# A change to a kernel

A Trainium2 kernel in Tile for eight cores. Each change is traced through the code before it is run; then its result is given, and at the end why.

## The inputs

From the reference program:

~~~python
kernel_name = 'mk_decoder_postln_d1_seqx_r8_6158b8'
~~~

The reference program's inputs, by name, type and shape, before any split over the cores:

~~~text
x: bfloat16 [32, 64, 128]
ctx_1024: bfloat16 [32, 64, 128]
L0_attn_in_proj_w: bfloat16 [384, 128]
L0_attn_in_proj_b: bfloat16 [384]
L0_attn_out_proj_w: bfloat16 [128, 128]
L0_attn_out_proj_b: bfloat16 [128]
L0_xattn_Wq: bfloat16 [128, 128]
L0_xattn_bq: bfloat16 [128]
L0_xattn_Wk: bfloat16 [128, 128]
L0_xattn_bk: bfloat16 [128]
L0_xattn_Wv: bfloat16 [128, 128]
L0_xattn_bv: bfloat16 [128]
L0_xattn_Wo: bfloat16 [128, 128]
L0_xattn_bo: bfloat16 [128]
L0_ffn_sW1: bfloat16 [1, 128, 512]
L0_ffn_sb1: bfloat16 [1, 512]
L0_ffn_sW2: bfloat16 [1, 512, 128]
L0_ffn_sb2: bfloat16 [1, 128]
L0_ffn_rW1: bfloat16 [15, 128, 256]
L0_ffn_rb1: bfloat16 [15, 256]
L0_ffn_rW2: bfloat16 [15, 256, 128]
L0_ffn_rb2: bfloat16 [15, 128]
L0_ffn_gW: bfloat16 [128, 15]
L0_ffn_gb: bfloat16 [15]
~~~

## The kernel

This version passes the check below.

~~~python
from concourse import mybir
import numpy as np
import ml_dtypes
AF = mybir.ActivationFunctionType
ALU = mybir.AluOpType
AX = mybir.AxisListType
BF = mybir.dt.bfloat16
F32 = mybir.dt.float32
EPS = 1e-5
def input_shard_spec():
    ax = ("core_a", "core_b", "hbm")
    return {"x": (None, ax, None), "ctx_1024": (ax, None, None)}
def _consts():
    p = np.arange(128)
    ident = np.eye(128)
    maskq = ((p[:, None] % 32) // 8 == np.arange(4)[None, :]).astype(np.float64)
    sel = np.zeros((128, 8, 32))
    for g in range(4):
        for b in range(8):
            sel[32 * g + b, b, :] = -1.0
    res = np.eye(128)
    res[0:127, 127] = -1.0
    res[127, :] = 0.0
    parts = [ident, maskq, -ident, sel.reshape(128, 256), res, 2.0 * res]
    return np.concatenate(parts, axis=1).astype(ml_dtypes.bfloat16)
def kernel(tc, ins, outs):
    with tc.manual_schedule():
        _body(tc, ins, outs)
def _body(tc, ins, outs):
    nc = tc.nc
    out = outs[0]
    V, A, G, SP = nc.vector, nc.scalar, nc.gpsimd, nc.sync
    def mm(o, l, r, start=True, stop=True, tp=None):
        return nc.tensor.matmul(o, lhsT=l, rhs=r, start=start, stop=stop, skip_group_check=True, tile_position=tp)
    T = nc.tensor.transpose
    cd = nc.inline_tensor(_consts(), name="kconsts")
    with tc.sbuf_pool(name="sb", bufs=1) as pool, tc.psum_pool(name="ps", bufs=1) as pp:
        def sb(name, shape, dt=BF):
            return pool.tile(shape, dt, name=name)
        def ps(name, shape, bank, dt=F32):
            return pp.tile(shape, dt, name=name, offset=2048 * bank)
        xs = [sb(f"xs{t}", [128, 128]) for t in range(2)]
        xv = ins["x"].rearrange("s (t b) e -> t b s e", t=2)
        ct = sb("ct", [128, 516])
        ws = sb("ws", [128, 2, 128])
        wv = sb("wv", [128, 128])
        inb = sb("inb", [1, 384])
        cs = sb("cs", [128, 2, 128])
        wos = sb("wos", [128, 128])
        wx = sb("wx", [128, 2, 128])
        NW = 512 + 3840
        W = sb("W", [128, NW + 144])
        Wb = sb("Wb", [128, NW + 144])
        bxt = sb("bxt", [128, 4, 32])
        bv = sb("bv", [1, 128])
        wop = sb("wop", [128, 2, 8, 128])
        vxb = sb("vxb", [128, 2, 16, 2, 32])
        res = sb("res", [128, 2, 128])
        ob = sb("ob", [1, 128])
        rb2 = sb("rb2", [15, 128])
        w2s = sb("w2s", [128, 4, 128])
        w2r = sb("w2r", [128, 15, 2, 128])
        G.dma_start(out=xs[1][:], in_=xv[1])
        G.dma_start(out=inb[:], in_=ins["L0_attn_in_proj_b"][:].unsqueeze(0))
        wsv = ins["L0_attn_in_proj_w"].rearrange("(k p) i -> p k i", p=128)
        G.dma_start(out=bv[:], in_=ins["L0_xattn_bv"][:].unsqueeze(0))
        G.dma_start(out=ob[:], in_=ins["L0_attn_out_proj_b"][:].unsqueeze(0))
        G.dma_start(out=W[127:128, NW + 16:NW + 144], in_=ins["L0_xattn_bq"][:].unsqueeze(0))
        G.dma_start(out=Wb[127:128, NW + 16:NW + 144], in_=cd[127:128, 516:644])
        SP.dma_start(out=ct[:, 0:132], in_=cd[:, 0:132])
        A.dma_start(out=ws[:, 0:2], in_=wsv[:, 0:2])
        SP.dma_start(out=xs[0][:], in_=xv[0])
        A.preload_act_table_set("natural_log_exp_and_others")
        SP.dma_start(out=wv[:], in_=wsv[:, 2])
        SP.dma_start(out=cs[:], in_=ins["ctx_1024"].rearrange("n t e -> (n t) e").rearrange("(t p) e -> p t e", p=128))
        SP.dma_start(out=wos[:], in_=ins["L0_attn_out_proj_w"][:, :])
        SP.dma_start(out=ct[:, 132:516], in_=cd[:, 132:516])
        for i, k in ((1, "v"), (0, "k")):
            SP.dma_start(out=wx[:, i, :], in_=ins["L0_xattn_W" + k][:, :])
        SP.dma_start(out=W[0:127, NW + 16:NW + 144], in_=ins["L0_xattn_Wq"][0:127, :])
        SP.dma_start(out=Wb[0:127, NW + 16:NW + 144], in_=ins["L0_xattn_Wq"][127:128, :].to_broadcast([127, 128]))
        SP.dma_start(out=W[0:127, 0:512], in_=ins["L0_ffn_sW1"][0, 0:127, :])
        SP.dma_start(out=Wb[0:127, 0:512], in_=ins["L0_ffn_sW1"][0, 127:128, :].to_broadcast([127, 512]))
        def load_w1(e0, e1):
            c = slice(512 + 256 * e0, 512 + 256 * e1)
            n = e1 - e0
            SP.dma_start(out=W[0:127, c].rearrange("d (e f) -> d e f", e=n),
                         in_=ins["L0_ffn_rW1"][e0:e1, 0:127, :].rearrange("e d f -> d e f"))
            SP.dma_start(out=Wb[0:127, c].rearrange("d (e f) -> d e f", e=n),
                         in_=ins["L0_ffn_rW1"][e0:e1, 127:128, :].rearrange("e d f -> d e f").to_broadcast([127, n, 256]))
        load_w1(0, 7)
        SP.dma_start(out=W[0:127, NW:NW + 15], in_=ins["L0_ffn_gW"][0:127, :])
        SP.dma_start(out=Wb[0:127, NW:NW + 15], in_=ins["L0_ffn_gW"][127:128, :].to_broadcast([127, 15]))
        ones = sb("ones", [1, 256])
        V.memset(ones[:], 1.0)
        epst = sb("epst", [128, 1], F32)
        V.memset(epst[:], EPS)
        mhalf = sb("mhalf", [128, 1], F32)
        V.memset(mhalf[:], -0.5)
        nm = sb("nm", [128, 4, 32])
        V.memset(nm[:], 0.0)
        vX = sb("vX", [128, 2, 4, 4, 4, 9])
        V.memset(vX[:].rearrange("p a q h b c -> p (a q h b c)"), 0.0)
        yc1 = sb("yc1", [128, 2, 128])
        dr1 = sb("dr1", [128, 2, 128])
        x1s = sb("x1s", [128, 256])
        V.memset(x1s[96:128, :], 1.0)
        x2T = [sb(f"x2T{p}", [128, 128]) for p in range(2)]
        for p in range(2):
            V.memset(x2T[p][96:128, :], 1.0)
        V.memset(bxt[:], 0.0)
        wqp = sb("wqp", [128, 16, 32])
        G.memset(wqp[:], 0.0)
        for b4 in range(4):
            V.memset(vX[32 * b4:32 * b4 + 32, :, :, :, b4, 8:9].rearrange("p a q h c -> p (a q h) c"), 1.0)
        G.memset(wop[:], 0.0)
        V.memset(vxb[:], 0.0)
        G.dma_start(out=bxt[0:16, :, 0:8], in_=ins["L0_xattn_bk"].rearrange("(c d) -> c d", d=8).unsqueeze(1).to_broadcast([16, 4, 8]))
        def late_loads():
            G.dma_start(out=res[0:127], in_=cd[0:127, 516:772].rearrange("p (a c) -> p a c", a=2))
            G.dma_start(out=res[127:128, 0, :], in_=ins["L0_xattn_bo"][:].unsqueeze(0))
            G.dma_start(out=res[127:128, 1, :], in_=ins["L0_ffn_sb2"][:, :])
            wo2 = ins["L0_xattn_Wo"].rearrange("(g c d) e -> g d c e", g=2, c=8)
            for g in range(2):
                for n2 in range(2):
                    r = 64 * g + 32 * n2
                    G.dma_start(out=wop[r:r + 8, n2, :, :], in_=wo2[g])
            G.dma_start(out=W[127:128, NW:NW + 15], in_=ins["L0_ffn_gb"][:].unsqueeze(0))
            G.dma_start(out=W[127:128, 0:512], in_=ins["L0_ffn_sb1"][:, :])
            G.dma_start(out=W[127:128, 512:NW], in_=ins["L0_ffn_rb1"].rearrange("e f -> (e f)").unsqueeze(0))
            G.dma_start(out=rb2[:], in_=ins["L0_ffn_rb2"][:, :])
        def warm(n, bank):
            wt = ps(f"warm{len(warms)}", [128, 512], bank)
            warms.append(wt)
            for _ in range(n):
                mm(wt[:], ident, ct[:, 0:512])
        warms = []
        def fold(a, b):
            V.tensor_tensor(W[0:127, a:b], W[0:127, a:b], Wb[0:127, a:b], ALU.subtract)
        ident = ct[:, 0:128]
        maskq = ct[:, 128:132]
        negi = ct[:, 132:260]
        sel = ct[:, 260:516]
        xT = sb("xT", [128, 256])
        pwT = ps("pwT", [128, 2, 128], 5, BF)
        for k in range(2):
            T(pwT[:, k, :], ws[:, k, :], ident)
        for t in (1, 0):
            pxT = ps(f"pxT{t}", [128, 128], 4 if t == 0 else 2, BF)
            T(pxT[:], xs[t][:], ident)
            V.tensor_copy(xT[:, 128 * t:128 * t + 128], pxT[:])
        pQ = [ps(f"pQ{k}", [128, 256], 6 - 3 * k) for k in range(2)]
        for k in range(2):
            mm(pQ[k][:], inb[:, 0:128], ones[:], stop=False)
        maskf = sb("maskf", [128, 4], F32)
        V.tensor_copy(maskf[:], maskq)
        wT = sb("wT", [128, 3, 128])
        A.copy(wT[:, 0:2], pwT[:])
        pK = ps("pK", [128, 256], 7)
        pV = ps("pV", [128, 2, 128], 4)
        for t_, c in ((pQ[0], 0), (pQ[1], 0), (pK, 1)):
            mm(t_[:], wT[:, c, :], xT[:], start=(c == 1))
        pwV = ps("pwV", [128, 128], 5, BF)
        T(pwV[:], wv[:], ident)
        kT = sb("kT", [128, 8, 32])
        qbd = sb("qbd", [128, 8, 4, 32])
        pQv = [t_[:].rearrange("p (b s) -> p b s", b=8) for t_ in pQ]
        qv = V.tensor_tensor(qbd[:, :, 0:2].rearrange("p b h s -> p h b s"),
                             pQv[0].unsqueeze(1).to_broadcast([128, 2, 8, 32]),
                             maskq[:, 0:2].unsqueeze(2).unsqueeze(3).to_broadcast([128, 2, 8, 32]), ALU.mult)
        for h in (2, 3):
            qa = A.activation(qbd[:, :, h], pQv[1], AF.Copy, scale=maskf[:, h:h + 1])
            tc.declare_no_dep(qa.ins, qv.ins, reason="disjoint heads")
        V.tensor_copy(kT[:].rearrange("p b s -> p (b s)"), pK[:])
        V.tensor_copy(wT[:, 2], pwV[:])
        S1a = ps("S1a", [128, 4, 512], 0)
        for hq in range(4):
            r = slice(32 * hq, 32 * hq + 32)
            for b in range(8):
                mm(S1a[:, hq, 32 * b:32 * b + 32], qbd[r, b].rearrange("p h s -> p (h s)"), kT[r, b, :], tp=(32 * hq, 0))
        for bh in range(2):
            mm(pV[:, bh, :], ones[:, 0:128], inb[:, 256:384], start=(bh == 0), stop=False)
        for bh in range(2):
            mm(pV[:, bh, :], xT[:, 128 * bh:128 * bh + 128], wT[:, 2, :], start=False)
        for a in range(2):
            V.tensor_reduce(nm[:, 2 * a:2 * a + 2, 0:8],
                            S1a[:, 2 * a:2 * a + 2, 0:256].rearrange("p q (b k) -> p q b k", k=32), AX.X, ALU.max)
        pcT = ps("pcT", [128, 256], 7, BF)
        for t in range(2):
            T(pcT[:, 128 * t:128 * t + 128], cs[:, t, :], ident)
        cT = sb("cT", [128, 256])
        V.tensor_copy(cT[:], pcT[:])
        wop_perm = sb("wosp", [128, 4, 4, 8])
        V.tensor_copy(wop_perm[:], wos[:].rearrange("o (hq h d) -> o h hq d", hq=4, h=4))
        for b4 in range(4):
            r = slice(32 * b4, 32 * b4 + 32)
            A.copy(vX[r, :, :, :, b4, 0:8].rearrange("p a q h d -> p (a q h) d"), pV[r].rearrange("p a (g d) -> p (a g) d", d=8))
        pnT = ps("pnT", [128, 128], 5, BF)
        T(pnT[:], nm[:].rearrange("p q b -> p (q b)"), ident)
        nmT = sb("nmT", [128, 128])
        V.tensor_copy(nmT[:], pnT[:])
        S1b = S1a[:, :, 256:512]
        for hq in range(4):
            r = slice(32 * hq, 32 * hq + 32)
            for bh in range(2):
                for b4 in range(4):
                    b = 4 * bh + b4
                    mm(S1b[32 * b4:32 * b4 + 32, hq, 128 * bh:128 * bh + 128], kT[r, b, :],
                       qbd[r, b].rearrange("p h s -> p (h s)"), start=(bh == 0), stop=False, tp=(32 * hq, 32 * b4))
        pT = sb("pT", [128, 4, 256])
        for hq in range(4):
            r = slice(32 * hq, 32 * hq + 32)
            for bh in range(2):
                mm(S1b[:, hq, 128 * bh:128 * bh + 128], sel[r, 128 * bh:128 * bh + 128], nmT[r, :],
                   start=False, tp=(32 * hq, 0))
        poW = ps("poW", [128, 128], 5, BF)
        T(poW[:], wop_perm[:].rearrange("o h q d -> o (h q d)"), ident)
        owT = sb("owT", [128, 128])
        V.tensor_copy(owT[:], poW[:])
        pVr = ps("pVr", [128, 2, 128], 6)
        for p in range(2):
            mm(pVr[:, p, :], cT[:, 128 * p:128 * p + 128], wx[:, 1, :], start=(p == 0), stop=False)
            mm(pVr[:, p, :], ones[:, 0:128], bv[:], start=False)
        vr = sb("vr", [128, 2, 128])
        V.tensor_copy(vr[:], pVr[:])
        vd = nc.dram_tensor("vscratch", [256, 128], BF)
        SP.dma_start(out=vd[:, :].rearrange("(p t) e -> t p e", p=2), in_=vr[:])
        vd4 = vd[:, :].rearrange("(p n h r) (c d) -> p n r c h d", p=2, n=2, h=16, c=16)
        load_w1(7, 15)
        for p in range(2):
            for n2 in range(2):
                for r4 in range(4):
                    SP.dma_start(out=vxb[64 * n2 + r4:64 * n2 + 64:4, p, :, n2, 0:8], in_=vd4[p, n2, r4])
        SP.dma_start(out=w2s[:], in_=ins["L0_ffn_sW2"][0].rearrange("(p k) d -> p k d", k=4))
        SP.dma_start(out=w2r[:], in_=ins["L0_ffn_rW2"].rearrange("e (p j) d -> p e j d", j=2))
        for a in range(2):
            A.activation(pT[:, 2 * a:2 * a + 2, :], S1a[:, 2 * a:2 * a + 2, 256:512], AF.Exp, scale=8.0 ** -0.5)
        V.tensor_tensor(wqp[:, :, 0:8], W[:, NW + 16:NW + 144].rearrange("e (c d) -> e c d", d=8),
                        Wb[:, NW + 16:NW + 144].rearrange("e (c d) -> e c d", d=8), ALU.subtract)
        A1 = ps("A1", [128, 2, 4, 4, 9], 6)
        for hq in range(4):
            for bh in range(2):
                for h in range(4):
                    mm(A1[32 * h:32 * h + 32, bh, hq], pT[:, hq, 128 * bh + 32 * h:128 * bh + 32 * h + 32],
                       vX[:, bh, hq, h], tp=(0, 32 * h))
        pY = [ps(f"pY{t}", [128, 128], 4 + t) for t in range(2)]
        for t in range(2):
            mm(pY[t][:], xT[:, 128 * t:128 * t + 128], ident, stop=False)
            mm(pY[t][:], ones[:, 0:128], ob[:], start=False, stop=False)
        rc = sb("rc", [128, 2, 4, 4], F32)
        V.reciprocal(rc[:], A1[:, :, :, :, 8])
        om = sb("om", [128, 2, 4, 4, 8])
        oT = sb("oT", [128, 2, 128])
        for t in range(2):
            V.tensor_tensor(om[:, t].rearrange("p b q d -> p q b d"), A1[:, t, :, :, 0:8],
                            rc[:, t].unsqueeze(3).to_broadcast([128, 4, 4, 8]), ALU.mult)
        for t in range(2):
            V.transpose(oT[:, t, :], om[:, t].rearrange("p b q d -> p (b q d)"))
            mm(pY[t][:], oT[:, t, :], owT[:], start=False)
        def heads8(pt, wsrc, src, m=8, cr=range(16)):
            for c in cr:
                for j in range(4):
                    mm(pt[32 * j:32 * j + m, c, :], wsrc[:, m * c:m * c + m], src(j),
                       start=(m == 32 and c % 8 == 0), tp=(0, 32 * j))
        cTv = cT[:].rearrange("e (n hh j r) -> e n hh j r", n=4, hh=4, j=4)
        csrc = lambda j: cTv[:, :, :, j, :].rearrange("e n hh r -> e (n hh) r")
        pKx = ps("pKx", [128, 16, 64], 2)
        for k in range(2):
            mm(pKx[:, 8 * k:8 * k + 8, :], bxt[:].rearrange("c j d -> c (j d)"),
               ident[:, 8 * k:8 * k + 8].unsqueeze(2).to_broadcast([128, 8, 64]), stop=False)
        heads8(pKx, wx[:, 0], csrc, cr=range(12))
        st = sb("l1s", [128, 2, 6], F32)
        mv = sb("l1m", [128, 2, 2], F32)
        rs = sb("l1r", [128, 2], F32)
        for t in range(2):
            V.bn_stats(st[:, t, :], pY[t][:])
            V.bn_aggr(mv[:, t, :], st[:, t, :])
            A.activation(rs[:, t:t + 1], mv[:, t, 1:2], AF.Ln, bias=epst[:])
            A.activation(rs[:, t:t + 1], rs[:, t:t + 1], AF.Exp, scale=-0.5)
        x1sv = x1s[:].rearrange("e (s b) -> e b s", b=8)
        px1 = [ps(f"px1{t}", [128, 128], 7 * t) for t in range(2)]
        for t in range(2):
            V.tensor_scalar(yc1[:, t, :], pY[t][:], mv[:, t, 0:1], None, ALU.subtract)
        for t in range(2):
            V.tensor_scalar(dr1[:, t, :], ident, rs[:, t:t + 1], None, ALU.mult)
            mm(px1[t][:], yc1[:, t, :], dr1[:, t, :])
            cp = A.copy if t == 0 else V.tensor_copy
            cp(x1sv[0:127, 4 * t:4 * t + 4, :], px1[t][0:127].rearrange("e (b s) -> e b s", b=4))
        x1r = sb("x1r", [128, 8, 32])
        with tc.collective(replica_groups=[list(range(8))], shared_outs=[x1r[:]], sems=1) as cc:
            cc.remote_dma_broadcast_einops(x1r[:], x1s[:], remote_sem=cc.sems[0], rearrange="R p (S c) -> S p R c")
            late_loads()
            cc.wait_inc(cc.sems[0], 16, acquire=[x1r[:]])
        heads8(pKx, wx[:, 0], csrc, cr=range(12, 16))
        warm(3, 6)
        def pm(t):
            return t.rearrange("p c (g r) -> p c g r", r=4)
        kx = sb("kx", [128, 16, 16, 4])
        qx = sb("qx", [128, 16, 16, 4])
        A.copy(kx[:].rearrange("p g c r -> p c g r"), pm(pKx[:]))
        fold(0, 2304)
        x1tok = sb("x1tok", [128, 4, 8, 8])
        G.tensor_copy(x1tok[:], x1r[:].rearrange("e R (n b) -> e n R b", n=4))
        x1v = x1r[:].rearrange("e (hh jl) (n jh r) -> e hh jl n jh r", jl=2, n=4, jh=2)
        pQx = ps("pQx", [128, 16, 64], 4)
        heads8(pQx, wqp[:].rearrange("e c d -> e (c d)"),
               lambda j: x1v[:, :, j // 2, :, j % 2, :].rearrange("e hh n r -> e n hh r"), m=32)
        warm(1, 6)
        qd = qx[:].rearrange("p g c r -> p c g r")
        for g in range(2):
            qe = A.copy(qd[:, 0:8, 8 * g:8 * g + 8], pm(pQx[:])[:, 0:8, 8 * g:8 * g + 8])
            V.tensor_copy(qd[:, 8:16, 8 * g:8 * g + 8], pm(pQx[:])[:, 8:16, 8 * g:8 * g + 8])
        kxv = kx[:].rearrange("p (n hh) c r -> p n hh (c r)", n=4)
        qxv = qx[:].rearrange("p (n hh) c r -> p n hh (c r)", n=4)
        S2 = [ps(f"S2{p}", [128, 4, 512], 4 * p) for p in range(2)]
        S2v = [S2[p][:, :, 0:256].rearrange("p j (h t) -> p j h t", h=4) for p in range(2)]
        E = [sb(f"E{p}", [128, 4, 4, 64]) for p in range(2)]
        En = [sb(f"En{p}", [128, 4, 4, 64]) for p in range(2)]
        mx = sb("mx", [128, 2, 64])
        rcx = sb("rcx", [128, 2, 64])
        for p in range(2):
            if p == 1:
                warm(1, 6)
            for n2 in range(2):
                n = 2 * p + n2
                for hh in range(4):
                    for j in range(4):
                        r = slice(32 * j, 32 * j + 8)
                        mm(S2v[p][64 * n2:64 * n2 + 64, j, hh, :], kxv[r, n, hh], qxv[r, n, hh],
                           start=(hh == 0), stop=False, tp=(32 * j, 64 * n2))
        for p in range(2):
            V.tensor_reduce(mx[:, p, :], S2v[p].rearrange("p j h t -> p t j h"), AX.XY, ALU.max)
            for j in range(4):
                mm(S2v[p][:, j], negi, mx[:, p, :].unsqueeze(1).to_broadcast([128, 4, 64]), start=False)
            if p == 1:
                fold(2304, NW + 15)
            A.activation(E[p][:].rearrange("p j h t -> p j (h t)"), S2[p][:, :, 0:256], AF.Exp, scale=128.0 ** -0.5)
        for p in range(2):
            pD = ps(f"pD{p}", [128, 64], 4 * p)
            for i in range(16):
                mm(pD[:], ident, E[p][:, i // 4, i % 4, :], start=(i == 0), stop=(i == 15))
            with nc.allow_low_precision(reason="softmax weights are bf16"):
                V.reciprocal(rcx[:, p, :], pD[:])
            V.tensor_tensor(En[p][:], E[p][:], rcx[:, p, :].unsqueeze(1).unsqueeze(1).to_broadcast([128, 4, 4, 64]), ALU.mult)
        obx = sb("obx", [128, 2, 8, 16, 4])
        A2 = [[ps(f"A2{p}{k}", [128, 8, 32], 4 * p + 1 + k) for k in range(2)] for p in range(2)]
        py = [ps(f"py{p}", [128, 128], 4 * p + 3) for p in range(2)]
        for p in range(2):
            for h in range(16):
                for g in range(2):
                    mm(A2[p][h // 8][64 * g:64 * g + 64, h % 8, :], vxb[:, p, h].rearrange("q n d -> q (n d)"),
                       En[p][:, h % 4, h // 4, 32 * g:32 * g + 32], tp=(0, 64 * g))
            mm(py[p][:], x1tok[:, 2 * p:2 * p + 2].rearrange("e n R b -> e (n R b)"), res[:, 0, :], stop=False)
            for k, eng in ((0, A.copy), (1, V.tensor_copy if p else A.copy)):
                eng(obx[:, p, :, 8 * k:8 * k + 8].rearrange("q c h r -> q h c r"),
                    A2[p][k][:].rearrange("q h (c r) -> q h c r", c=8))
        mvs = {}
        yc2 = sb("yc2", [128, 2, 128])
        dr2 = sb("dr2", [128, 2, 128])
        def ln_stats(name, y, act=False):
            s_ = sb(name + "s", [128, 6], F32)
            m_ = sb(name + "m", [128, 2], F32)
            r_ = sb(name + "r", [128, 1], F32)
            V.bn_stats(s_[:], y)
            V.bn_aggr(m_[:], s_[:])
            if act:
                A.activation(r_[:], m_[:, 1:2], AF.Ln, bias=epst[:])
                A.activation(r_[:], r_[:], AF.Exp, scale=-0.5)
                mvs[name] = (m_, r_)
                return
            G.tensor_scalar(r_[:], m_[:, 1:2], EPS, None, ALU.add)
            G.tensor_tensor(r_[:], r_[:], mhalf[:], ALU.pow)
            mvs[name] = (m_, r_)
        def ln_apply(name, dst, y):
            m_, r_ = mvs[name]
            V.tensor_scalar(dst, y, m_[:, 0:1], r_[:], ALU.subtract, ALU.mult)
        for p in range(2):
            for c in range(8):
                for n2 in range(2):
                    mm(py[p][64 * n2:64 * n2 + 64, :], obx[:, p, c].rearrange("q h r -> q (h r)"), wop[:, n2, c, :],
                       start=False, tp=(0, 64 * n2))
            ln_stats(f"l2{p}", py[p][:], act=True)
            V.tensor_scalar(yc2[:, p, :], py[p][:], mvs[f"l2{p}"][0][:, 0:1], None, ALU.subtract)
        A.preload_act_table_set("gelu_and_others")
        warm(2, 4)
        def x2_finish(p):
            px2 = ps(f"px2{p}", [128, 128], 4 * p)
            V.tensor_scalar(dr2[:, p, :], ident, mvs[f"l2{p}"][1][:], None, ALU.mult)
            mm(px2[:], yc2[:, p, :], dr2[:, p, :])
            V.tensor_copy(x2T[p][0:127, :], px2[0:127, :])
        gate = sb("gate", [128, 2, 15], F32)
        gT = [sb(f"gT{p}", [15, 128]) for p in range(2)]
        pl = ps("pl", [128, 2, 16], 7)
        plv = pl[:, :, 0:15]
        def logits(p):
            mm(pl[:, p, 0:15], x2T[p][:], W[:, NW:NW + 15], start=(p == 0))
        rt = {n: sb("rt" + n, [128, 2, k], F32) for n, k in
              (("m8", 8), ("d", 15), ("th", 15), ("msk", 15), ("den", 15), ("ex", 15), ("sm", 1))}
        gbf = sb("gbf", [128, 2, 15])
        def router(p):
            m8, d, th, msk, den, ex, sm = (rt[n][:, p, :] for n in ("m8", "d", "th", "msk", "den", "ex", "sm"))
            lg = pl[:, p, 0:15]
            V.max(m8, lg)
            V.tensor_tensor(d, lg, m8[:, 0:1].to_broadcast([128, 15]), ALU.subtract)
            A.activation(th, d, AF.Tanh, scale=0.5)
            V.tensor_tensor(msk, lg, m8[:, 2:3].to_broadcast([128, 15]), ALU.is_ge)
            yield
            V.tensor_scalar(den, th, -1.0, 1.0, ALU.mult, ALU.add)
            V.reciprocal(den, den)
            yield
            V.scalar_tensor_tensor(ex, th, 1.0, den, ALU.add, ALU.mult)
            V.tensor_reduce(sm, ex, AX.X, ALU.add)
            V.tensor_tensor(ex, ex, msk, ALU.mult)
            yield
            V.reciprocal(sm, sm)
            V.tensor_tensor(gate[:, p, :], ex, sm.to_broadcast([128, 15]), ALU.mult)
            V.tensor_copy(gbf[:, p, :], gate[:, p, :])
            yield
        def gate_T(p):
            pg = ps(f"pg{p}", [128, 128], 4, BF)
            T(pg[0:15, :], gbf[:, p, :], ident)
            V.tensor_copy(gT[p][:], pg[0:15, :])
        w1sv = W[:, 0:512].rearrange("d (p k) -> d k p", k=4)
        w1rv = W[:, 512:NW].rearrange("d (e p j) -> d e j p", e=15, j=2)
        groups = [[("s", k) for k in range(4)] + [("r", e, j) for e in (0, 1) for j in (0, 1)]]
        for e0, e1 in ((2, 6), (6, 10), (10, 13), (13, 15)):
            groups.append([("r", e, j) for e in range(e0, e1) for j in (0, 1)])
        NG = len(groups)
        steps = [(p, g) for p in range(2) for g in range(NG)]
        hbs, ygs = {}, {}
        F = [None, None]
        def up(i):
            p, g = steps[i]
            grp = groups[g]
            H = ps(f"H{i}", [128, 8, 128], 2 * (i % 2))
            for k, ch in enumerate(grp):
                w = w1sv[:, ch[1], :] if ch[0] == "s" else w1rv[:, ch[1], ch[2], :]
                mm(H[:, k, :], w, x2T[p][:], start=(k % 4 == 0))
            hb = sb(f"hb{i}", [128, 8, 128])
            A.activation(hb[:, 0:len(grp), :], H[:, 0:len(grp), :], AF.Gelu)
            if i == len(steps) - 1:
                A.preload_act_table_set("natural_log_exp_and_others")
            hbs[i] = hb
        def down(i):
            p, g = steps[i]
            grp, hb = groups[g], hbs[i]
            exps = [(ch[1], k) for k, ch in enumerate(grp) if ch[0] == "r" and ch[2] == 0]
            ne = len(exps)
            Y = ps(f"Y{i}", [128, 4, 128], 6 + i % 2)
            for q, (e, k) in enumerate(exps):
                mm(Y[:, q, :], hb[:, k, :], w2r[:, e, 0, :], start=(q == 0), stop=False)
                mm(Y[:, q, :], hb[:, k + 1, :], w2r[:, e, 1, :], start=False)
            if g == 0:
                F[p] = ps(f"F{p}", [128, 128], 5 - p)
                mm(F[p][:], x2T[p][:], res[:, 1, :], start=True, stop=False)
                for k in range(4):
                    mm(F[p][:], hb[:, k, :], w2s[:, k, :], start=False, stop=False)
            yg = sb(f"yg{i}", [128, 4, 128])
            e0 = exps[0][0]
            V.tensor_tensor(yg[:, 0:ne, :], Y[:, 0:ne, :],
                            gate[:, p, e0:e0 + ne].unsqueeze(2).to_broadcast([128, ne, 128]), ALU.mult)
            if ne >= 2 and i < NS - 4 and g < NG - 1:
                h = ne // 2
                G.tensor_tensor(yg[:, 0:h, :], yg[:, 0:h, :], yg[:, ne - h:ne, :], ALU.add)
                ne = ne - h
            ygs[i] = (yg, ne)
        def acc(i):
            p, g = steps[i]
            yg, ne = ygs[i]
            for q in range(ne):
                mm(F[p][:], ident, yg[:, q, :], start=False)
            if g == 1:
                mm(F[p][:], gT[p][:], rb2[:], start=False)
        every = [sb(f"every{p}", [32, 8, 512]) for p in range(2)]
        ov = out.rearrange("(R p n) (u two) e -> p (n u) R (two e)", R=8, p=2, two=4)
        yo = [sb(f"yo{p}", [128, 128]) for p in range(2)]
        def finish(p):
            ln_apply(f"l3{p}", yo[p][:], F[p][:])
            with tc.collective(replica_groups=[list(range(8))], shared_outs=[every[p][:]], sems=1) as cc:
                cc.remote_dma_broadcast_einops(every[p][:], yo[p][:], remote_sem=cc.sems[0],
                                               repeat="R (p two) f -> S p R (two f)", sizes={"two": 4})
                cc.wait_inc(cc.sems[0], 16, acquire=[every[p][:]])
                SP.dma_start(out=ov[p], in_=every[p][:])
        NS = len(steps)
        x2_finish(0)
        warm(1, 2)
        logits(0)
        rg = [router(p) for p in range(2)]
        next(rg[0])
        up(0)
        x2_finish(1)
        for _ in rg[0]:
            pass
        logits(1)
        up(1)
        up(2)
        sched = {4: [0], 5: [1], 6: [2], 7: [3, 4], 8: [5], 9: [6], 10: [7], 11: [8, 9]}
        for i in range(2, NS + 2):
            if 2 < i < NS:
                up(i)
            if i == 7:
                gate_T(1)
            if i - 2 < NS:
                down(i - 2)
                next(rg[1], None)
            if i == 3:
                gate_T(0)
            for k in sched.get(i, ()):
                acc(k)
                if steps[k][1] == NG - 1:
                    ln_stats(f"l3{steps[k][0]}", F[steps[k][0]][:], act=(k == NS - 1))
            if i == 9:
                finish(0)
        finish(1)
~~~

## The check

Each version is built for the chip and then run in the instruction-level simulator with its race detector on. The run must end, and the outputs must be finite and agree with the reference within bounds. A version can fail by a data race, a semaphore race, a deadlock, NaN or inf, wrong values, a read of memory that it has not written, or a refusal by the build. The simulator fills memory that was never written with NaN and refuses most reads of bytes that still belong to an earlier tile. Tile gives a tile its slot at its first write; tiles of one tag take their slots in the order in which the code first writes them, while other ready work may be reordered; a deadlock over slots is found when the kernel is built.

## Change 1, to the kernel above

~~~diff
--- before.py
+++ after.py
@@ -129,11 +129,11 @@
             G.dma_start(out=W[127:128, 0:512], in_=ins["L0_ffn_sb1"][:, :])
             G.dma_start(out=W[127:128, 512:NW], in_=ins["L0_ffn_rb1"].rearrange("e f -> (e f)").unsqueeze(0))
             G.dma_start(out=rb2[:], in_=ins["L0_ffn_rb2"][:, :])
-        def warm(n, bank):
+        def warm(n, bank, cols=512):
             wt = ps(f"warm{len(warms)}", [128, 512], bank)
             warms.append(wt)
             for _ in range(n):
-                mm(wt[:], ident, ct[:, 0:512])
+                mm(wt[:, 0:cols], ident, ct[:, 0:cols])
         warms = []
         def fold(a, b):
             V.tensor_tensor(W[0:127, a:b], W[0:127, a:b], Wb[0:127, a:b], ALU.subtract)
@@ -292,7 +292,8 @@
             late_loads()
             cc.wait_inc(cc.sems[0], 16, acquire=[x1r[:]])
         heads8(pKx, wx[:, 0], csrc, cr=range(12, 16))
-        warm(3, 6)
+        warm(2, 6)
+        warm(1, 6, 256)
         def pm(t):
             return t.rearrange("p c (g r) -> p c g r", r=4)
         kx = sb("kx", [128, 16, 16, 4])
@@ -306,10 +307,15 @@
         heads8(pQx, wqp[:].rearrange("e c d -> e (c d)"),
                lambda j: x1v[:, :, j // 2, :, j % 2, :].rearrange("e hh n r -> e n hh r"), m=32)
         warm(1, 6)
+        qes = []
         qd = qx[:].rearrange("p g c r -> p c g r")
         for g in range(2):
-            qe = A.copy(qd[:, 0:8, 8 * g:8 * g + 8], pm(pQx[:])[:, 0:8, 8 * g:8 * g + 8])
-            V.tensor_copy(qd[:, 8:16, 8 * g:8 * g + 8], pm(pQx[:])[:, 8:16, 8 * g:8 * g + 8])
+            for k, eng in ((0, A.copy), (1, V.tensor_copy if g == 0 else A.copy)):
+                qe = eng(qd[:, 8 * k:8 * k + 8, 8 * g:8 * g + 8], pm(pQx[:])[:, 8 * k:8 * k + 8, 8 * g:8 * g + 8])
+                for o, oe in qes:
+                    if (oe == A.copy) != (eng == A.copy):
+                        tc.declare_no_dep(qe.ins, o.ins, reason="disjoint heads")
+                qes.append((qe, eng))
         kxv = kx[:].rearrange("p (n hh) c r -> p n hh (c r)", n=4)
         qxv = qx[:].rearrange("p (n hh) c r -> p n hh (c r)", n=4)
         S2 = [ps(f"S2{p}", [128, 4, 512], 4 * p) for p in range(2)]
@@ -367,6 +373,8 @@
                 A.activation(r_[:], m_[:, 1:2], AF.Ln, bias=epst[:])
                 A.activation(r_[:], r_[:], AF.Exp, scale=-0.5)
                 mvs[name] = (m_, r_)
+                if name == "l20":
+                    A.preload_act_table_set("gelu_and_others")
                 return
             G.tensor_scalar(r_[:], m_[:, 1:2], EPS, None, ALU.add)
             G.tensor_tensor(r_[:], r_[:], mhalf[:], ALU.pow)
@@ -374,18 +382,22 @@
         def ln_apply(name, dst, y):
             m_, r_ = mvs[name]
             V.tensor_scalar(dst, y, m_[:, 0:1], r_[:], ALU.subtract, ALU.mult)
+        def x2_diag(p):
+            V.tensor_scalar(dr2[:, p, :], ident, mvs[f"l2{p}"][1][:], None, ALU.mult)
         for p in range(2):
             for c in range(8):
                 for n2 in range(2):
                     mm(py[p][64 * n2:64 * n2 + 64, :], obx[:, p, c].rearrange("q h r -> q (h r)"), wop[:, n2, c, :],
                        start=False, tp=(0, 64 * n2))
-            ln_stats(f"l2{p}", py[p][:], act=True)
+            ln_stats(f"l2{p}", py[p][:], act=(p == 0))
+            if p == 1:
+                x2_diag(0)
             V.tensor_scalar(yc2[:, p, :], py[p][:], mvs[f"l2{p}"][0][:, 0:1], None, ALU.subtract)
-        A.preload_act_table_set("gelu_and_others")
         warm(2, 4)
         def x2_finish(p):
             px2 = ps(f"px2{p}", [128, 128], 4 * p)
-            V.tensor_scalar(dr2[:, p, :], ident, mvs[f"l2{p}"][1][:], None, ALU.mult)
+            if p == 1:
+                x2_diag(1)
             mm(px2[:], yc2[:, p, :], dr2[:, p, :])
             V.tensor_copy(x2T[p][0:127, :], px2[0:127, :])
         gate = sb("gate", [128, 2, 15], F32)
@@ -488,11 +500,11 @@
         rg = [router(p) for p in range(2)]
         next(rg[0])
         up(0)
-        x2_finish(1)
+        up(1)
         for _ in rg[0]:
             pass
+        x2_finish(1)
         logits(1)
-        up(1)
         up(2)
         sched = {4: [0], 5: [1], 6: [2], 7: [3, 4], 8: [5], 9: [6], 10: [7], 11: [8, 9]}
         for i in range(2, NS + 2):
~~~

### Trace

1. The hunks in order.
   - `warm` gains `cols` and writes `wt[:, 0:cols]`.
   - `warm(3, 6)` becomes `warm(2, 6)` plus `warm(1, 6, 256)`, on bank 6.
   - The `qx` evacuation of `pQx` (tile offset bank 4) gets a list `qes`, a new engine choice and `tc.declare_no_dep` calls.
   - `ln_stats` preloads the gelu set after "l20".
   - `x2_diag` is split out of `x2_finish`. "l21" goes to `act=False`, so its rsqrt is done on `G`. The later `preload` call is removed.
   - `up(1)` moves ahead of the rest of router 0, and `x2_finish(1)` moves behind it.

2. Warm. Is a half-written `wt` ever read? `warms` serves only to number the tiles, and no line reads a warm tile. The names stay unique because `len(warms)` grows with each call. `ct[:, 0:256]` was loaded by the two SP loads of `ct`, columns 0:132 and 132:516. Both warm calls run on TensorE into bank 6, where matmuls complete in program order. Nothing is left open.

3. Geometry of `pQx`. The line is `pQx = ps("pQx", [128, 16, 64], 4)`, F32. One `c` is 64 × 4 = 256 bytes, so c 0..7 fill 2048 bytes, which is bank 4, and c 8..15 fill bank 5. All 128 partitions are used, so every copy touches all four quadrants.

4. The copy loop by hand.
   - g=0, k=0: `A.copy`, c 0:8, columns 0:32 of each c, bank 4. `qes` is empty.
   - g=0, k=1: `V.tensor_copy`, c 8:16, columns 0:32, bank 5. It is declared independent of the ScalarE copy in bank 4.
   - g=1, k=0: `A.copy`, c 0:8, columns 32:64, bank 4. It is declared independent of the VectorE copy in bank 5.
   - g=1, k=1: the expression `V.tensor_copy if g == 0 else A.copy` picks `A.copy`, c 8:16, columns 32:64, bank 5. Against `qes[1]` (VectorE, bank 5) the test `(oe == A.copy) != (eng == A.copy)` is True != False, since `oe` is `V.tensor_copy` and `eng` is `A.copy`. So it is declared independent of that too.

5. Are the `qx` writes disjoint? `qx` is laid out g, c, r. The four blocks pair c halves with g halves, so no byte is written twice. The SBUF side of "disjoint heads" holds, although for the last pair it is the g range that differs and not the heads.

6. Is the PSUM side safe for each declared pair? Pairs one and two put ScalarE in bank 4 and VectorE in bank 5, which are different RAMs. The last pair puts both engines in bank 5, in all quadrants. The Trainium skill (PSUM page) says two different engines on one bank × quadrant at once raise `PSUM_COLLISION`. It names a ScalarE read with a VectorE read, and says disjoint columns do not help. Disjoint columns are what this pair has.

7. Does anything else order the VectorE g=0 read and the ScalarE g=1, k=1 read? ScalarE queue order puts the latter behind two ScalarE copies, neither of which waits for VectorE: the first has no VectorE predecessor in the loop, and the second was declared free of it. VectorE's copy waits for the matmuls of c 8..15, and so does ScalarE's last copy. That common predecessor does not order the two. The first VectorE instruction afterwards is the `mx` reduce, which comes too late to help. No printed edge remains between them.

8. Could timing keep them apart anyway? `heads8` writes c in increasing order, so bank 4 is complete after c=7, and the two bank-4 copies need only that. They read 8 × 8 × 4 = 256 elements each, about (172+256)/1.2 ≈ 357 ns by the skill's VectorE table, so about 0.7 µs for the pair. Meanwhile c 8..15 adds 32 matmuls with 64 moving columns, a comparable length of time. VectorE's bank-5 read, (120+256)/0.96 ≈ 390 ns, then begins near the end of that stretch, close to when ScalarE reaches its own bank-5 read. Overlap is plausible and no line prevents it. Before the change the same-bank pairs across engines kept the order that Tile draws.

9. Later users of those bytes. `S2[1]` occupies banks 4..7 and must wait for `pQx` to be released, which depends on all accessors. The declarations concern pairs of copies, not the matmuls that read `qx`. This closes.

10. Activation tables. After "l20", does ScalarE need Ln or Exp before the final l3? "l21" now takes the branch `G.tensor_scalar(... EPS ...)` and `ALU.pow` with `mhalf`, all [128,1] F32 in SBUF, which GpSimd may touch. The `E[p]` exps and the `obx` copies were issued earlier. The return to the natural-log set stays in `up` at the last step. The value of `r_` is still (var+eps)^-0.5.

11. `x2_diag(0)` runs at p=1, after "l20" filled `mvs`. `x2_diag(1)` runs inside `x2_finish(1)`, after "l21" did. `dr2` is therefore written before each `px2` matmul, once per p.

12. The reorder. `up(1)` is step (0,1) and reads `x2T[0]`, already finished. H1 lies in banks 2 and 3, where `py0` (bank 3) was last read by the p=0 `yc2` and `warm(1, 2)` has no reader. `px21` takes bank 4, clear of H0 and H1. `logits(1)` uses start=False on columns 16..30 of bank 7, whose bits `logits(0)` cleared; nothing writes bank 7 in between, so it overwrites. ScalarE order is tanh, gelu 0, gelu 1, and none of these waits on `x2_finish(1)`. No cycle forms.

13. Weighing. The only fault found is the ScalarE/VectorE pair in bank 5, whose edge is removed by the last `declare_no_dep`. Everything else closes. The remaining doubt is whether two unordered reads of one bank are reported when only the columns differ, or only when their times overlap. The forecast is a data race reported as a PSUM bank conflict on `pQx`.

Verdict before the run: it fails with a data race (chance of passing: 30 in 100).

### Result

The version failed with a data race.

~~~text
concourse.bass_interp.WorkerRaceCondition: Worker process crashed during simulation: 1 (exit code 1), 2 (exit code 1), 3 (exit code 1), 4 (exit code 1), 5 (exit code 1), 6 (exit code 1), 7 (exit code 1), 8 (exit code 1)
Worker 1 raised bass_rust.PsumBankConflict: PSUM bank conflict (core 0): Activation READ(pQx_501) and the earlier DVE READ(pQx_501) both use PSUM bank 5, partitions 0-31, and nothing orders them: the earlier instruction is DVE instruction #44 and engine Activation is only synchronized with DVE instructions through #42. Two engines may not access one 2048-byte PSUM bank within the same 32-partition quadrant at the same time, reads included and whether or not their bytes overlap (here partitions 0-127 on DVE and 0-127 on Activation): the bank is one single-ported RAM per partition and the hardwa [cut]
Prior Instruction I-569 : DVE TensorCopy wait:S[PE_88]>=267 out=[dt.bfloat16@qx_496_set+32:[[1024, 128], [4, 8], [64, 8], [1, 4]]] in=[dt.float32@pQx_501_set+512:[[1024, 128], [64, 8], [1, 32]]]  update:S[DVE_88]++1 layer=timed_kernel
Current Instruction I-571 : ACT TensorCopy out=[dt.bfloat16@qx_496_set+544:[[1024, 128], [4, 8], [64, 8], [1, 4]]] in=[dt.float32@pQx_501_set+544:[[1024, 128], [64, 8], [1, 32]]]  update:S[Activation_88]+=2 layer=timed_kernel
Prior Instruction Traceback:
File "kernel.py", line 28, in kernel
_body(tc, ins, outs)
File "kernel.py", line 314, in _body
qe = eng(qd[:, 8 * k:8 * k + 8, 8 * g:8 * g + 8], pm(pQx[:])[:, 8 * k:8 * k + 8, 8 * g:8 * g + 8])
Current Instruction Traceba
~~~

## Trying a fix

Steps 6 and 7 found it: I-569 is the DVE read of `pQx` at +512 (#44), I-571 the Activation read at +544, both in bank 5, with synchronization only through #42. The repair must keep this edge: equal `k` means equal bank, so only pairs with different `k` may be declared independent.

~~~diff
--- before.py
+++ after.py
@@ -313,8 +313,8 @@
             for k, eng in ((0, A.copy), (1, V.tensor_copy if g == 0 else A.copy)):
                 qe = eng(qd[:, 8 * k:8 * k + 8, 8 * g:8 * g + 8], pm(pQx[:])[:, 8 * k:8 * k + 8, 8 * g:8 * g + 8])
-                for o, oe in qes:
-                    if (oe == A.copy) != (eng == A.copy):
+                for o, oe, ok in qes:
+                    if ok != k and (oe == A.copy) != (eng == A.copy):
                         tc.declare_no_dep(qe.ins, o.ins, reason="disjoint heads")
-                qes.append((qe, eng))
+                qes.append((qe, eng, k))
         kxv = kx[:].rearrange("p (n hh) c r -> p n hh (c r)", n=4)
         qxv = qx[:].rearrange("p (n hh) c r -> p n hh (c r)", n=4)
~~~

The last ScalarE copy now keeps its wait for the VectorE copy in bank 5, while both declared pairs span banks 4 and 5 and write disjoint bytes of `qx`. The wait points backwards in program order, so it adds no cycle. No tile or buffer grows. The remaining risk is a fault that the early stop hid in the reordered `up(1)`, the table preload or the GpSimd rsqrt; steps 10 to 12 close on those. Chance of passing: 88 in 100.

The patched version passed the check.

The run confirms that the version passes with the bank-5 edge kept; the patched version was not run on a chip. The patch cures the fault: the last ScalarE copy now waits for the VectorE read. It gives up only the overlap of those two reads, while the engine choice and the two declared pairs across banks 4 and 5 stay.

## Why change 1 failed

The Trainium skill's PSUM page gives the deciding rule: two engines must be ordered on one bank × quadrant, reads and disjoint columns included. Before the change the `qx` copies had ScalarE read only bank 4 of `pQx` and VectorE only bank 5.

A run on the chip would be harmed if the reads overlap: the page measured collision errors and mostly wrong data. Whether these two overlap in time was not run.

The trace in hindsight. The forecast was right. Steps 6 and 7 decided it.

Step 8 is false in "Before the change the same-bank pairs across engines kept the order": there were none among the `qx` copies, since same-bank pairs shared an engine. Step 4 also gives the two sides of the test in the wrong order: with `oe` as `V.tensor_copy` and `eng` as `A.copy` it is False != True, which still holds, so its conclusion stands.

The overlap estimate in step 8 was not run, and the finding does not need it. The result settles the doubt of step 13: the message says nothing orders the reads and that overlapping bytes are not required. Steps 2 and 9 to 12 named no second fault, and the patched version keeps that code and passes.

To carry over. When a change moves a PSUM evacuation to another engine and adds `declare_no_dep`, work out the bank and quadrants of both operands for each declared pair. Disjoint output bytes do not make unordered reads of one bank × quadrant by two engines safe.
